# A change to a kernel

A Trainium2 kernel in raw Bass. Each change is traced through the code before it is run; then its result is given, and at the end why.

## The inputs

The reference program's inputs, by name, type and shape:

~~~text
x: float32 [4, 512, 512]
ctx_2048: float32 [4, 512, 512]
mask_1x1xSxS2_fc1: float32 [1, 1, 512, 512]
mask_Bx1xSxS2_ff1: float32 [4, 1, 512, 512]
mask_BxS2_bf1: bool [4, 512]
L0_xattn_ln1_s: float32 [512]
L0_xattn_ln1_b: float32 [512]
L0_xattn_w_qkv: float32 [512, 1536]
L0_xattn_b_qkv: float32 [1536]
L0_xattn_w_ao: float32 [512, 512]
L0_xattn_b_ao: float32 [512]
L0_xattn_ln2_s: float32 [512]
L0_xattn_ln2_b: float32 [512]
L0_xattn_w_q: float32 [512, 512]
L0_xattn_b_q: float32 [512]
L0_xattn_w_kv: float32 [512, 1024]
L0_xattn_b_kv: float32 [1024]
L0_xattn_w_co: float32 [512, 512]
L0_xattn_b_co: float32 [512]
L0_xattn_ln3_s: float32 [512]
L0_xattn_ln3_b: float32 [512]
L0_xattn_w1: float32 [512, 2048]
L0_xattn_b1: float32 [2048]
L0_xattn_w2: float32 [2048, 512]
L0_xattn_b2: float32 [512]
L1_xattn_ln1_w: float32 [512]
L1_xattn_ln1_b: float32 [512]
L1_xattn_q_w: float32 [512, 512]
L1_xattn_q_b: float32 [512]
L1_xattn_k_w: float32 [512, 512]
L1_xattn_k_b: float32 [512]
L1_xattn_v_w: float32 [512, 512]
L1_xattn_v_b: float32 [512]
L1_xattn_cproj_w: float32 [512, 512]
L1_xattn_cproj_b: float32 [512]
L1_xattn_ln2_w: float32 [512]
L1_xattn_ln2_b: float32 [512]
L1_xattn_fc_w: float32 [512, 2048]
L1_xattn_fc_b: float32 [2048]
L1_xattn_proj_w: float32 [2048, 512]
L1_xattn_proj_b: float32 [512]
~~~

## The kernel

This version passes the check below. Parts that the changes do not touch are left out, as marked.

~~~python
import concourse.bass as bass
from concourse import mybir
from contextlib import ExitStack
P = 128
B, S, D = 4, 512, 512
HEADS, HD = 16, 32
HID = 4 * D
KT = D // P
TT = S // P
G = P // HD
NG = HEADS // G
EPS = 1e-5
SCALE = HD ** -0.5
MASKED = 1.7014118346046923e38
ITEMS = NG * TT * G
S_BANKS, T_BANKS, U_RING, PT_RING = 2, 2, 4, 5
LAG_T = 3
LAG_AV = LAG_T + 2
LAG_NORM = LAG_AV + KT + 1
STEPS = ITEMS + LAG_NORM + 1
UP = HID // 2 // P
SLOTS = 4
# ... lines 23 to 28 stand in the diff
V_AT = [ITEMS + at for at in (3, 5, 9, 10)]
# ... lines 30 to 36 stand in the diff
        return
    engine.wait_ge(sem, value)
def alone(engine, held):
    engine.sem_inc(held, 1)
class Phase:
    pass
class Counts:
# ... lines 44 to 47 left out
    def add(self, name, n):
        self.at[name] = self[name] + n
def xattn_program(nc, ins, out):
# ... lines 51 to 67 left out
        ph = Phase()
        ph.kind, ph.src, ph.dst, ph.weights = kind, src, dst, weights
        ph.ln, ph.bq, ph.bk, ph.bv, ph.out_bias = ln, bq, bk, bv, bo
        ph.attention, ph.cross = True, kind != "self"
        ph.tiles = 2 * TT if ph.cross else TT
        ph.pro_jobs = ph.tiles + 2 + TT
        ph.resid_src = src
        phases.append(ph)
    def mlp_phase(half, src, resid_src, dst, weights, ln, b1, b2):
        ph = Phase()
        ph.kind, ph.src, ph.resid_src, ph.dst, ph.weights = "mlp", src, resid_src, dst, weights
        ph.ln, ph.b1, ph.half, ph.out_bias = ln, b1, half, b2
        ph.attention, ph.cross = False, False
        ph.tiles = TT
        ph.pro_jobs = TT
# ... lines 83 to 105 left out
    for ph in phases:
        names = list(ph.ln) + ([ph.bq[0], ph.bk[0], ph.bv[0]] if ph.attention else [ph.b1])
        for name in names:
            if name not in vec_at:
                vec_at[name] = vec_cols
# ... lines 111 to 118 stand in the diff
        ph.nxt = phases[index + 1] if index + 1 < len(phases) else None
        ph.base = {k: counts[k] for k in names}
        ph.job0, ph.dfree0 = job, dfree
        nxt_jobs = ph.nxt.pro_jobs if ph.nxt else 0
        if ph.attention:
            ph.jobs = 2 * (NG - 1) + ph.pro_jobs + TT
            ph.dfrees = ph.jobs
            counts.add("item", B * ITEMS)
            counts.add("tentry", B * (ITEMS + NG))
            counts.add("group", B * NG)
            counts.add("qk", B * NG)
            counts.add("enc", B * TT * ph.cross)
            counts.add("mask", {"self": TT, "cross": B * TT, "keys": B}[ph.kind])
        else:
            ph.jobs = UP + TT + TT
            ph.dfrees = 2 * TT
            counts.add("afree", B * UP)
            counts.add("h", B * UP)
        job += B * ph.jobs - ph.pro_jobs + nxt_jobs
        dfree += B * ph.dfrees - ph.pro_jobs + nxt_jobs
# ... lines 139 to 146 stand in the diff
    ctx = ExitStack()
    with ctx:
        def sb(name, shape, dt=f32):
            return ctx.enter_context(nc.sbuf_tensor(name, shape, dt))
        def sem(name):
            return ctx.enter_context(nc.semaphore(name))
        w_hi = sb("w_hi", [P, SLOTS, KT, D], f32r)
        w_lo = sb("w_lo", [P, SLOTS, KT, D], f32r)
        xin = sb("xin", [P, 2, D])
# ... lines 156 to 159 left out
        q_stack = sb("q_stack", [P, 2, G, S], f32r)
        k_stack = sb("k_stack", [P, 2, G, S], f32r)
# ... lines 162 to 176 left out
        mask = sb("mask", [P, TT, S])
        maskadd = sb("maskadd", [P, TT, S])
        mask_u8 = mask[:, TT - 1, 0:P].bitcast(u8)
        res = sb("res", [P, 2, D])
        y32_of = {True: res[:, :, :].rearrange("p s (k q) -> p s k q", q=P),
                  False: mask[:, 0:2, :].rearrange("p s (k q) -> p s k q", q=P)}
        obias = sb("obias", [P, D])
# ... lines 184 to 213 left out
        job_done = sem("job_done")
        job_freed = sem("job_freed")
# ... lines 216 to 226 left out
        rspread_done = sem("rspread_done")
        ctx_done = sem("ctx_done")
        ctx_hi_done = sem("ctx_hi_done")
# ... lines 230 to 238 stand in the diff
            return t[bass.ds(b * S + tt * P, P), :]
        def vec(name, c):
            return vecs[:, vec_at[name] + c:vec_at[name] + c + 1]
        def t_entry(n):
            j = n // (TT * G)
            return n + sum(1 for jj in range(NG) if n > rb_item(jj))
        def rb_item(j):
            return min((j + 1) * TT * G - 1 + LAG_AV - LAG_T, ITEMS - 1)
        def rb_entry(j):
            return rb_item(j) + j + 1
        def rb_step(j):
            return (j + 1) * TT * G - 1 + LAG_AV
# ... lines 251 to 267 stand in the diff
            return ([("up", m) for m in range(UP)] + pro[0:2] + [("down", 0), ("down", 1)] + pro[2:4]
                    + [("down", 2), ("down", 3)] + pro[4:] + tail)
        def mlp_freed(ph, b, order, l):
# ... lines 271 to 273 left out
            if order[l][0] == "up":
                return True, b * UP + (ph.base["afree"] + l + 1)
            return False, d0 + (ph.dfree0 + sum(1 for kind, _ in order[:l + 1] if kind != "up"))
        def raw_of(ph, piece):
            shared = ph.index and phases[ph.index - 1].attention and piece < 3 * KT
            return (w_raw_qk if shared else w_raw)[:, piece % RAW, :]
        @block.sync
        def _(sp):
            def load_tile(to, tile, rep, before):
                ph, b = to
                if before is not None:
                    sp.wait_ge(job_done, rep + before)
                    alone(sp, sp_held)
                s = tile % 2
                src = ph.src if tile < TT else ctx_in
                sp.dma_start(xin[:, s, :], dram_rows(src, b, tile % TT)).then_inc(x_loaded[s], 16)
            def stack(ph, b, j, which, freed):
                st = (q_stack, k_stack)[which]
                sp.wait_ge(job_freed, freed)
                alone(sp, sp_held)
                places = ((0, qk_hi), (1, qk_lo), (2, qk_hi)) if which == 0 else ((0, qk_hi), (1, qk_hi), (2, qk_lo))
                for g in range(G):
                    for r, part in places:
# ... lines 297 to 315 stand in the diff
            def load_out_bias(ph):
                sp.dma_start(obias[:, :], ins[ph.out_bias].rearrange("(a n) -> a n", a=1).broadcast_to([P, D]))\
                    .then_inc(bias_loaded, 16)
            def load_mask(to, qt):
                sp.dma_start(mask[:, qt, :], dram_rows(mask_shared if to[0].kind == "self" else mask_batch, to[1], qt))\
# ... lines 321 to 341 stand in the diff
                        if n == LOAD_AT[tile]:
                            load_tile(to, tile, rep, None if tile < 2 else kp + tile - 1)
                    for qt in range(TT):
                        if to[0].kind == "cross" and n == group3 + G * qt + 5:
                            sp.wait_ge(scores_read, b * ITEMS + (ph.base["item"] + group3 + G * (qt + 1)))
                            alone(sp, sp_held)
                            load_mask(to, qt)
                    if to[0].kind == "keys" and n == group3 + 5:
                        sp.wait_ge(mask_done, b + (ph.base["mask"] + 1))
                        alone(sp, sp_held)
                        load_keys(to)
# ... lines 353 to 365 stand in the diff
                def freed(job):
                    return mlp_freed(ph, b, order, order.index(job))[1]
                def tile(t):
                    load_tile(to, t, rep, None if t < 2 else k + order.index(("tile", t - 2)) + 1)
                sp.wait_ge(job_done, rep + (k + 1))
                alone(sp, sp_held)
# ... lines 372 to 376 left out
                load_res(ph, b, 0)
                load_res(ph, b, 1)
# ... lines 379 to 381 left out
                store(ph, b, 0, freed(("down", 0)))
# ... lines 383 to 396 left out
            first = phases[0]
# ... lines 398 to 413 left out
        def _(pool):
# ... lines 415 to 419 left out
            def weight_low(ph, piece):
                slot, kt = divmod(piece, KT)
                pool.wait_ge(w_hi_done, ph.base["weight"] + piece + 1)
                nc.gpsimd.tensor_tensor(w_lo[:, slot, kt, :], raw_of(ph, piece), w_hi[:, slot, kt, :].bitcast(f32),
                                        ALU.subtract).then_inc(w_lo_done, 1)
            def ln_power(ph, b, t):
                n = b * TT + (ph.base["tile_ln"] + t + 1)
                pool.wait_ge(ln_mom, n)
                alone(pool, pool_held)
                nc.gpsimd.tensor_scalar(rstd[:, t % 2, 0:1], moments[:, t % 2, 1:2], EPS, None, ALU.add).then_inc(ln_eps, 1)
                pool.wait_ge(ln_eps, n)
                nc.gpsimd.tensor_tensor(rstd[:, t % 2, 1:2], rstd[:, t % 2, 0:1], minus_half[:, :], ALU.pow).then_inc(ln_rstd, 1)
            def y_low(ph, b, t, y32):
                pool.wait_ge(y_hi_done, b * TT + (ph.base["tile_ln"] + t + 1))
                nc.gpsimd.tensor_tensor(yT_lo[:, :, t * P:(t + 1) * P], y32[:, t % 2, :, :],
                                        yT_hi[:, :, t * P:(t + 1) * P].bitcast(f32), ALU.subtract).then_inc(y_lo_done, 1)
            def spread(ph, b, j):
                group = b * NG + (ph.base["group"] + j)
                pool.wait_ge(rinv_done, group + 1)
                ge(pool, ctx_lo_done, group)
                if ph.index == 0 and j == 0:
                    pool.wait_ge(vec_turned, 1)
                alone(pool, pool_held)
# ... lines 443 to 453 stand in the diff
                        if n == LN_AT[t] + 3:
                            y_low(*to, t, y32_of[True])
                    for j in range(NG):
                        if n == rb_step(j) - 1:
# ... lines 458 to 466 stand in the diff
                fresh = to and to[0] is not ph
                if to:
                    ln_power(*to, 0)
# ... lines 470 to 488 left out
            first = phases[0]
# ... lines 490 to 496 left out
            for ph in phases:
                if ph.out_bias:
                    pool.wait_ge(bias_loaded, 16 * (ph.base["bias"] + 1))
                bodies(pool, ph, attention_body if ph.attention else mlp_body)
        @block.tensor
        def _(pe):
# ... lines 503 to 507 left out
            def bank_free(ph, rep, k):
                ge(pe, job_freed, rep + (k - 1 + freed_dd(ph)))
            def transposes(k, slot):
# ... lines 511 to 513 left out
                ins_.then_inc(job_done, 1)
            def ln_job(ph, b, t, k):
                pe.wait_ge(ln_norm, b * TT + (ph.base["tile_ln"] + t + 1))
                transposes(k, t % 2)
            def enc_job(ph, b, t, k):
                s = t % 2
                pe.wait_ge(x_loaded[s], 16 * (b * (ph.tiles // 2) + (ph.base[f"x{s}"] + TT // 2 + t // 2 + 1)))
                transposes(k, s)
            def weights_ready(ph, slot):
                pe.wait_ge(w_lo_done, ph.base["weight"] + KT * (slot + 1))
            def y_ready(ph, b):
                pe.wait_ge(y_lo_done, b * TT + (ph.base["tile_ln"] + TT))
# ... lines 526 to 530 left out
            def v_job(ph, tt, k):
                hi, lo = (encT_hi, encT_lo) if ph.cross else (yT_hi, yT_lo)
                t = slice(tt * P, (tt + 1) * P)
                for kt in range(KT):
                    last = three(job_bank_of(k)[:, :], (hi[:, kt, t], lo[:, kt, t]),
                                 (w_hi[:, 2, kt, :], w_lo[:, 2, kt, :]), kt == 0, kt == KT - 1)
                last.then_inc(job_done, 1)
            def qk_job(ph, j, which, k, parts=range(KT)):
                for kt in parts:
                    last = qk_part(ph, j, which, k, kt)
                    if kt == KT - 1:
                        last.then_inc(job_done, 1)
# ... lines 543 to 547 left out
            def scores(ph, b, n):
                j, r = divmod(n, TT * G)
                qt, g = divmod(r, G)
                group = b * NG + (ph.base["qk"] + j)
                if r == 0:
                    for which in range(2):
                        pe.wait_ge(stacked[which], 16 * 3 * G * (group + 1))
                if n >= S_BANKS:
                    done = rowmin_done if ph.kind == "keys" else scores_read
                    pe.wait_ge(done, b * ITEMS + (ph.base["item"] + n - S_BANKS + 1))
                mm(score_bank[n % S_BANKS][:, :], q_stack[0:3 * HD, j % 2, g, qt * P:(qt + 1) * P],
                   k_stack[0:3 * HD, j % 2, g, :], start=True, stop=True).then_inc(scores_done, 1)
            def trans_bank_free(ph, b, e):
                if e >= T_BANKS:
                    pe.wait_ge(trans_read, b * (ITEMS + NG) + (ph.base["tentry"] + e - T_BANKS + 1))
            def transpose_item(ph, b, n):
                e = t_entry(n)
                pe.wait_ge(exp_done, b * ITEMS + (ph.base["item"] + n + 1))
                trans_bank_free(ph, b, e)
                for kt in range(KT):
                    last = nc.tensor.transpose(trans_bank[e % T_BANKS][:, kt * P:(kt + 1) * P],
                                               probs[:, n % U_RING, kt * P:(kt + 1) * P], ident[:, :])
                last.then_inc(trans_done, 1)
            def values(ph, b, step, rep, k):
                for kt in range(KT):
# ... lines 573 to 577 left out
                    if kt == 0:
                        if m == 0:
                            pe.wait_ge(job_freed, rep + (k + freed_dd(ph)))
                        if r == 0 and j >= 2:
                            pe.wait_ge(ctx_done, b * NG + (ph.base["group"] + j - 1))
                        pe.wait_ge(trans_read, b * (ITEMS + NG) + (ph.base["tentry"] + t_entry(m) + 1))
                    product = mm(av_bank[j % 2][HD * g:HD * (g + 1), qt * P:(qt + 1) * P],
                                 v_sb[:, kt, j * P + HD * g:j * P + HD * (g + 1)], pT[:, m % PT_RING, kt, :],
                                 start=kt == 0, stop=kt == KT - 1)
                    if kt == KT - 1:
                        product.then_inc(av_done, 1)
            def reciprocals(ph, b, j):
                e = rb_entry(j)
                pe.wait_ge(rspread_done, b * NG + (ph.base["group"] + j + 1))
                trans_bank_free(ph, b, e)
                for qt in range(TT):
# ... lines 594 to 610 stand in the diff
                    if n < ITEMS:
                        scores(ph, b, n)
                    if 0 <= n - LAG_T < ITEMS:
                        transpose_item(ph, b, n - LAG_T)
                    values(ph, b, n, rep, k)
# ... lines 616 to 627 stand in the diff
                                        y_ready(*to)
                                    else:
                                        pe.wait_ge(job_freed, rep + (kp + to[0].tiles + dd))
                                    if to[0] is not ph:
                                        weights_ready(to[0], which)
                                bank_free(ph, rep, kq)
                            if jj < NG:
                                qk_job(ph, jj, which, kq, parts)
                            else:
                                qk_job(to[0], 0, which, kq, parts)
                    for tile in range(to[0].tiles):
                        if n == TILE_AT[tile]:
                            bank_free(ph, rep, kp + tile)
                            prologue_tile(*to, tile, kp + tile)
                    for tt in range(TT):
                        if to[0].attention and n == V_AT[tt]:
                            if to[0] is not ph:
                                weights_ready(to[0], 2)
# ... lines 646 to 656 stand in the diff
                y_ready(ph, b)
                for l, (kind, n) in enumerate(order):
                    by_act, freed = mlp_freed(ph, b, order, l - 2)
                    pe.wait_ge(job_freed_act if by_act else job_freed, freed)
                    if kind == "up":
                        if n % KT == 0:
                            weights_ready(ph, n // KT)
                        c = slice((n % KT) * P, (n % KT + 1) * P)
                        for kt in range(KT):
                            end = three(job_bank_of(k + l)[:, :], (w_hi[:, n // KT, kt, c], w_lo[:, n // KT, kt, c]),
                                        (yT_hi[:, kt, :], yT_lo[:, kt, :]), kt == 0, kt == KT - 1)
                        end.then_inc(job_done, 1)
                    elif kind == "tile":
                        prologue_tile(*to, n, k + l)
                    elif kind == "down":
# ... lines 672 to 679 left out
                        end.then_inc(job_done, 1)
# ... lines 681 to 683 left out
                    else:
                        if n == 0:
                            y_ready(*to)
                        if n == 1:
                            pe.wait_ge(job_freed, mlp_freed(ph, b, order, order.index(("tile", to[0].tiles - 1)))[1])
# ... lines 689 to 693 left out
            first = phases[0]
# ... lines 695 to 708 left out
        def _(dve):
            def ln_moments(ph, b, t):
                s = t % 2
                n = b * TT + (ph.base["tile_ln"] + t + 1)
                dve.wait_ge(x_loaded[s], 16 * (b * (ph.tiles // 2) + (ph.base[f"x{s}"] + t // 2 + 1)))
                nc.vector.bn_stats(stats[:, s, :], xin[:, s, :]).then_inc(ln_stats, 1)
# ... lines 715 to 717 left out
            def ln_normalise(ph, b, t):
                s = t % 2
                dve.wait_ge(ln_rstd, b * TT + (ph.base["tile_ln"] + t + 1))
                nc.vector.tensor_scalar(xin[:, s, :], xin[:, s, :], moments[:, s, 0:1], rstd[:, s, 1:2],
                                        ALU.subtract, ALU.mult).then_inc(ln_norm, 1)
            def ln_scale(ph, b, t, done, bank_, y32):
                dve.wait_ge(job_done, done)
                if t >= 2:
                    dve.wait_ge(y_lo_done, b * TT + (ph.base["tile_ln"] + t - 1))
# ... lines 727 to 729 left out
                op.then_inc(job_freed, 1)
            def enc_low(ph, b, t, k):
                dve.wait_ge(enc_hi_done, b * TT + (ph.base["enc"] + t + 1))
                ts = slice(t * P, (t + 1) * P)
                nc.vector.tensor_tensor(encT_lo[:, :, ts], job_bank_of(k)[:, :].rearrange("p (k q) -> p k q", q=P),
                                        encT_hi[:, :, ts].bitcast(f32), ALU.subtract).then_inc(job_freed, 1)
            def qk_low(ph, b, j, which, k):
                name, c = (ph.bq, ph.bk)[which]
                dve.wait_ge(qk_hi_done, 2 * (b * NG + (ph.base["qk"] + j)) + (which + 1))
                nc.vector.scalar_tensor_tensor(out=qk_lo[:, which, :], in0=job_bank_of(k)[:, :], scalar=vec(name, c + j),
                                               in1=qk_hi[:, which, :].bitcast(f32), op0=ALU.add, op1=ALU.subtract)\
                    .then_inc(job_freed, 1)
            def v_copy(tt, rep, k, reader=None):
                dve.wait_ge(job_done, rep + (k + 1))
                if reader:
                    dve.wait_ge(av_done, reader[1] * ITEMS + (reader[0].base["item"] + ITEMS))
                nc.vector.tensor_copy(v_sb[:, tt, :], job_bank_of(k)[:, :]).then_inc(job_freed, 1)
            def front(ph, b, n):
                item = b * ITEMS + ph.base["item"]
                m_done = ph.base["mask"]
                qt = n // G % TT
                if ph.kind == "keys":
                    if n >= ITEMS:
                        return
                    dve.wait_ge(scores_done, item + (n + 1))
                    if n >= U_RING:
                        dve.wait_ge(trans_done, b * (ITEMS + NG) + (ph.base["tentry"] + t_entry(n - U_RING) + 1))
                    if n == 0:
                        dve.wait_ge(w_lo_done, ph.base["weight"] + PIECES)
# ... lines 759 to 764 left out
                if n < ITEMS:
                    dve.wait_ge(scores_done, item + (n + 1))
                    if n >= U_RING:
                        dve.wait_ge(trans_done, b * (ITEMS + NG) + (ph.base["tentry"] + t_entry(n - U_RING) + 1))
                    if n == 0:
                        dve.wait_ge(w_lo_done, ph.base["weight"] + PIECES)
                        dve.wait_ge(mask_done, m_done + TT if ph.kind == "self" else b * TT + (m_done + TT))
                    if n >= 1:
                        dve.wait_ge(scores_read, item + n)
# ... lines 774 to 776 left out
                if 1 <= n <= ITEMS:
                    m = n - 1
                    if n == ITEMS:
                        dve.wait_ge(scores_read, item + ITEMS)
                        alone(dve, dve_held)
                    nc.vector.tensor_tensor_reduce(out=probs[:, m % U_RING, :], in0=probs[:, m % U_RING, :],
                                                   in1=maskadd[:, m // G % TT, :], scale=1.0, scalar=3.0e38,
                                                   op0=ALU.add, op1=ALU.min, accum_out=rowmin[:, m:m + 1])\
                        .then_inc(rowmin_done, 1)
            def invert(ph, b, j):
                dve.wait_ge(exp_done, b * ITEMS + (ph.base["item"] + (j + 1) * TT * G))
                if j >= 1:
                    dve.wait_ge(rspread_done, b * NG + (ph.base["group"] + j))
                nc.vector.reciprocal(rinv[:, :], rowsum[:, j * TT * G:(j + 1) * TT * G]).then_inc(rinv_done, 1)
            def normalise(ph, b, j):
                dve.wait_ge(trans_read, b * (ITEMS + NG) + (ph.base["tentry"] + rb_entry(j) + 1))
                dve.wait_ge(av_done, b * ITEMS + (ph.base["item"] + TT * G * (j + 1)))
                nc.vector.tensor_tensor(ctx32[:, :], av_bank[j % 2][:, :], ctx32[:, :], ALU.mult).then_inc(ctx_done, 1)
            def ctx_low(ph, b, j):
                name, c = ph.bv
                dve.wait_ge(ctx_hi_done, b * NG + (ph.base["group"] + j + 1))
                nc.vector.scalar_tensor_tensor(out=ctxT_lo[:, j, :], in0=ctx32[:, :], scalar=vec(name, c + j),
# ... lines 799 to 811 stand in the diff
                    .then_inc(mask_done, 1)
            def keys_part(to):
                dve.wait_ge(mask_loaded[TT - 1], 16 * (to[1] + (to[0].base["mask"] // TT + 1)))
                nc.vector.tensor_scalar(maskadd[:, 0, :], mask_u8, 1.0, MASKED, ALU.subtract, ALU.mult)\
                    .then_inc(mask_done, 1)
            def hidden_low(ph, b, m):
# ... lines 818 to 834 stand in the diff
                        if n == rb_step(jj) - 2:
                            invert(ph, b, jj)
                        if n == norm_step(jj):
                            normalise(ph, b, jj)
                        if n == norm_step(jj) + 1:
                            ctx_low(ph, b, jj)
                    for t in range(TT):
                        if n == LN_AT[t]:
                            ln_moments(*to, t)
                        if n == LN_AT[t] + 1:
                            ln_normalise(*to, t)
                        if n == LN_AT[t] + 3:
                            ln_scale(*to, t, rep + (kp + t + 1), job_bank_of(kp + t), y32_of[True])
                        if to[0].cross and n == TILE_AT[TT + t] + 1:
                            enc_low(*to, t, kp + TT + t)
                        if to[0].kind == "cross" and n == group3 + G * t + 9:
                            dve.wait_ge(rowmin_done, b * ITEMS + (ph.base["item"] + group3 + G * (t + 1)))
                            mask_part(to, t)
                    if to[0].kind == "keys" and n == ITEMS:
                        dve.wait_ge(rowmin_done, b * ITEMS + (ph.base["item"] + ITEMS))
                        keys_part(to)
# ... lines 856 to 864 stand in the diff
                def place(job):
                    return k + order.index(job)
                def down(tt):
                    kk = place(("down", tt))
                    add_residual(ph, b, tt, rep + (kk + 1), kk)
# ... lines 870 to 899 left out
            first = phases[0]
# ... lines 901 to 913 left out
        def _(act):
            def y_high(ph, b, t, freed, y32):
                act.wait_ge(job_freed, freed)
                nc.scalar.activation(yT_hi[:, :, t * P:(t + 1) * P], y32[:, t % 2, :, :], ACT.Copy).then_inc(y_hi_done, 1)
            def enc_high(ph, b, t, rep, k):
                act.wait_ge(job_done, rep + (k + 1))
# ... lines 920 to 922 left out
            def qk_high(ph, b, j, which, rep, k):
                name, c = (ph.bq, ph.bk)[which]
                act.wait_ge(job_done, rep + (k + 1))
                ge(act, stacked[which], 16 * 3 * G * (b * NG + (ph.base["qk"] + j)))
                nc.scalar.activation(qk_hi[:, which, :], job_bank_of(k)[:, :], ACT.Identity, bias=vec(name, c + j))\
                    .then_inc(qk_hi_done, 1)
            def exponent(ph, b, n):
                act.wait_ge(rowmin_done, b * ITEMS + (ph.base["item"] + n + 1))
                nc.scalar.activation(probs[:, n % U_RING, :], probs[:, n % U_RING, :], ACT.Exp, bias=rowmin[:, n:n + 1],
                                     scale=-1.0, accum_out=rowsum[:, n:n + 1]).then_inc(exp_done, 1)
            def copy_item(ph, b, n):
                e = t_entry(n)
                act.wait_ge(trans_done, b * (ITEMS + NG) + (ph.base["tentry"] + e + 1))
                if n >= PT_RING:
                    act.wait_ge(av_done, b * ITEMS + (ph.base["item"] + n - PT_RING + 1))
                nc.scalar.activation(pT[:, n % PT_RING, :, :].rearrange("p k q -> p (k q)"), trans_bank[e % T_BANKS][:, :],
                                     ACT.Copy).then_inc(trans_read, 1)
            def copy_reciprocals(ph, b, j):
                e = rb_entry(j)
                act.wait_ge(trans_done, b * (ITEMS + NG) + (ph.base["tentry"] + e + 1))
                if j >= 1:
                    act.wait_ge(ctx_lo_done, b * NG + (ph.base["group"] + j))
                nc.scalar.activation(ctx32[:, :], trans_bank[e % T_BANKS][:, :], ACT.Copy).then_inc(trans_read, 1)
            def ctx_high(ph, b, j):
                name, c = ph.bv
                act.wait_ge(ctx_done, b * NG + (ph.base["group"] + j + 1))
                nc.scalar.activation(ctxT_hi[:, j, :], ctx32[:, :], ACT.Identity, bias=vec(name, c + j))\
                    .then_inc(ctx_hi_done, 1)
            def weight_fetch(ph, piece):
                slot, kt = divmod(piece, KT)
                if piece >= RAW:
                    act.wait_ge(w_lo_done, ph.base["weight"] + piece - RAW + 1)
                act.dma_start(raw_of(ph, piece), ph.weights[slot](kt)).then_inc(w_loaded[piece % RAW], 16)
            def weight_high(ph, piece, upto):
                slot, kt = divmod(piece, KT)
                if piece + RAW - 1 < upto:
                    weight_fetch(ph, piece + RAW - 1)
                act.wait_ge(w_loaded[piece % RAW], 16 * ((ph.base["weight"] + piece) // RAW + 1))
                nc.scalar.activation(w_hi[:, slot, kt, :], raw_of(ph, piece), ACT.Copy).then_inc(w_hi_done, 1)
            def weight_run(ph, first, upto):
                for piece in range(first, min(first + RAW - 1, upto)):
# ... lines 964 to 970 stand in the diff
                group3 = ITEMS - TT * G
                fresh = to[0] is not ph
                for n in range(STEPS):
                    j, i = divmod(n, TT * G)
                    m = n - LAG_T - 1
                    if 0 <= m < ITEMS:
                        copy_item(ph, b, m)
                    if 1 <= n <= ITEMS:
                        exponent(ph, b, n - 1)
                    for jj in range(NG):
                        if n == rb_step(jj) + 1:
                            copy_reciprocals(ph, b, jj)
                        if n == norm_step(jj):
                            ctx_high(ph, b, jj)
                    if fresh and n == PREFETCH:
                        act.wait_ge(job_done, rep + kp)
                        for which in range(2):
                            act.wait_ge(stacked[which], 16 * 3 * G * (ph.base["qk"] + B * NG))
                        for piece in range(RAW - 1):
                            weight_fetch(to[0], piece)
                    if fresh and 0 <= n - PREFETCH < 3 * KT:
                        weight_high(to[0], n - PREFETCH, 3 * KT)
                    for which in range(2):
                        for jj in range(1, NG):
                            if n == qk_at(jj, which)[-1] + 1:
                                qk_high(ph, b, jj, which, rep, k + 2 * (jj - 1) + which)
                        if to[0].attention and n == qk_at(NG, which)[-1] + 1:
                            if fresh:
                                act.wait_ge(w_lo_done, to[0].base["weight"] + 3 * KT)
                            qk_high(*to, 0, which, rep, kp + to[0].tiles + which)
                    for t in range(TT):
                        if n == LN_AT[t] + 3:
                            y_high(*to, t, rep + (kp + t + 1 + dd), y32_of[True])
# ... lines 1004 to 1010 stand in the diff
                order = mlp_order(to)
                fresh = to and to[0] is not ph
                def hidden_high(m):
                    act.wait_ge(job_freed_act, b * UP + (ph.base["afree"] + m + 1))
                    nc.scalar.activation(hT_hi[:, m, :], h32[:, m % 3, :, :].rearrange("p k q -> p (k q)"), ACT.Copy)\
                        .then_inc(h_hi_done, 1)
                for m in range(UP):
                    act.wait_ge(job_done, rep + (k + m + 1))
                    if m >= 3:
                        act.wait_ge(h_lo_done, b * UP + (ph.base["h"] + m - 2))
                    nc.scalar.activation(h32[:, m % 3, :, :].rearrange("p k q -> p (k q)"), job_bank_of(k + m)[:, :],
                                         ACT.Gelu_apprx_tanh, bias=vec(ph.b1, ph.half * UP + m)).then_inc(job_freed_act, 1)
# ... lines 1023 to 1031 left out
                if fresh:
# ... lines 1033 to 1035 left out
                    act.wait_ge(job_done, rep + (k + order.index(("down", 3)) + 1))
# ... lines 1037 to 1041 left out
            first = phases[0]
# ... lines 1043 to 1073 left out
~~~

## The check

Each version is built for the chip and then run in the instruction-level simulator with its race detector on. The run must end, and the outputs must be finite and agree with the reference within bounds. A version can fail by a data race, a semaphore race, a deadlock, NaN or inf, wrong values, a read of memory that it has not written, or a refusal by the build. The simulator fills memory that was never written with NaN and refuses most reads of bytes that still belong to an earlier tile.

## Change 1, to the kernel above

~~~diff
--- before.py
+++ after.py
@@ -23,6 +23,7 @@
 RAW = 4
 PIECES = SLOTS * KT
 PREFETCH = (NG - 1) * TT * G - 4
+OUT_AT = [5 + part * 11 // 16 for part in range(TT * KT)]
 LN_AT = [36 + 3 * t for t in range(TT)]
 TILE_AT = [at + 2 for at in LN_AT] + [49, 51, 54, 56]
 LOAD_AT = [LN_AT[0] - 2] * 2 + [TILE_AT[t - 2] + 1 for t in range(2, 2 * TT)]
@@ -30,7 +31,7 @@
 def qk_at(j, which):
     if j == 1:
         return [2 * which + part // 2 for part in range(KT)]
-    first = TT * G * (j - 1) - 6 if j < NG else ITEMS - 7
+    first = {2: 16, 3: 26, NG: ITEMS - 7}[j]
     return [first + KT * which + part for part in range(KT)]
 def ge(engine, sem, value):
     if isinstance(value, int) and value <= 0:
@@ -111,8 +112,8 @@
                 vec_names.append(name)
                 vec_cols += ins[name].shape[0] // P
     counts = Counts()
-    names = ("afree", "x0", "x1", "tile_ln", "item", "tentry", "group", "qk", "enc", "res0", "res1",
-             "store0", "store1", "bias", "mask", "weight", "h")
+    names = ("afree", "x0", "x1", "tile_ln", "item", "tentry", "group", "qk", "enc", "res0", "res1", "res2", "res3",
+             "store0", "store1", "store2", "store3", "bias", "mask", "weight", "h")
     job, dfree = phases[0].pro_jobs, phases[0].pro_jobs
     for index, ph in enumerate(phases):
         ph.index = index
@@ -139,8 +140,10 @@
         counts.add("tile_ln", B * TT)
         for s in range(2):
             counts.add(f"x{s}", B * ph.tiles // 2)
-            counts.add(f"res{s}", B * TT // 2)
-            counts.add(f"store{s}", B * TT // 2)
+        ph.res_slots = TT if ph.attention else 2
+        for s in range(ph.res_slots):
+            counts.add(f"res{s}", B * TT // ph.res_slots)
+            counts.add(f"store{s}", B * TT // ph.res_slots)
         if ph.out_bias:
             counts.add("bias", 1)
         counts.add("weight", PIECES)
@@ -230,9 +233,9 @@
         ctx_lo_done = sem("ctx_lo_done")
         h_hi_done = sem("h_hi_done")
         h_lo_done = sem("h_lo_done")
-        res_loaded = [sem(f"res_loaded{i}") for i in range(2)]
+        res_loaded = [sem(f"res_loaded{i}") for i in range(TT)]
         res_biased = sem("res_biased")
-        stored = [sem(f"stored{i}") for i in range(2)]
+        stored = [sem(f"stored{i}") for i in range(TT)]
         dve_held, pool_held, sp_held = sem("dve_held"), sem("pool_held"), sem("sp_held")
         block = ctx.enter_context(nc.Block())
         def dram_rows(t, b, tt):
@@ -251,17 +254,33 @@
         def norm_step(j):
             return (j + 1) * TT * G - 1 + LAG_NORM
         def bodies(engine, ph, body):
-            with engine.Fori(0, B - 1) as b:
-                body(ph, b, (ph, b + 1))
-            body(ph, B - 1, (ph.nxt, 0) if ph.nxt else None)
+            last = (ph.nxt, 0) if ph.nxt else None
+            if ph.attention:
+                body(ph, 0, (ph, 1), False)
+                with engine.Fori(1, B - 1) as b:
+                    body(ph, b, (ph, b + 1), True)
+                body(ph, B - 1, last, True)
+            else:
+                with engine.Fori(0, B - 1) as b:
+                    body(ph, b, (ph, b + 1))
+                body(ph, B - 1, last)
         def job_bank_of(k):
             return job_bank[k % 2]
-        def start(ph, b):
-            return b * ph.jobs, ph.job0
+        def start(ph, b, prev=False):
+            return b * ph.jobs, ph.job0 - TT * prev
+        def qk_place(k, prev, j, which):
+            return k + 2 * (j - 1) + which + TT * (prev and j > 1)
+        def pro_place(k, prev):
+            return k + 2 * (NG - 1) + TT * prev
+        def res_tile(ph, tt):
+            return res[:, tt, :] if tt < 2 else xin[:, tt - 2, :] if ph.attention else res[:, tt - 2, :]
+        def res_count(ph, b, tt, what, done):
+            slots = ph.res_slots
+            return 16 * (b * (TT // slots) + (ph.base[f"{what}{tt % slots}"] + tt // slots + done))
         def freed_dd(ph):
             return ph.dfree0 - ph.job0
-        def out_place(k, to):
-            return k + 2 * (NG - 1) + (to[0].pro_jobs if to else 0)
+        def out_place(k, to, prev):
+            return pro_place(k, prev) + (to[0].pro_jobs if to else 0)
         def mlp_order(to):
             pro = [("tile", t) for t in range(to[0].tiles)] if to else []
             tail = [("qk", w) for w in range(2)] + [("v", t) for t in range(TT)] if to and to[0].attention else []
@@ -297,19 +316,21 @@
                         sp.dma_start(st[HD * r:HD * (r + 1), j % 2, g, :].bitcast(f32),
                                      part[HD * g:HD * (g + 1), which, :].bitcast(f32)).then_inc(stacked[which], 16)
             def load_res(ph, b, tt):
-                s = tt % 2
-                if tt >= 2:
-                    sp.wait_ge(stored[s], 16 * (b * (TT // 2) + (ph.base[f"store{s}"] + tt // 2)))
+                s = tt % ph.res_slots
+                if tt >= ph.res_slots:
+                    sp.wait_ge(stored[s], res_count(ph, b, tt, "store", 0))
                     alone(sp, sp_held)
-                sp.dma_start(res[:, s, :], dram_rows(ph.resid_src, b, tt)).then_inc(res_loaded[s], 16)
+                sp.dma_start(res_tile(ph, tt), dram_rows(ph.resid_src, b, tt)).then_inc(res_loaded[s], 16)
             def store(ph, b, tt, freed):
                 sp.wait_ge(job_freed, freed)
                 alone(sp, sp_held)
-                sp.dma_start(dram_rows(ph.dst, b, tt), res[:, tt % 2, :]).then_inc(stored[tt % 2], 16)
+                sp.dma_start(dram_rows(ph.dst, b, tt), res_tile(ph, tt)).then_inc(stored[tt % ph.res_slots], 16)
+            def all_stored(ph, b):
+                for s in range(ph.res_slots):
+                    sp.wait_ge(stored[s], res_count(ph, b, TT - ph.res_slots + s, "store", 1))
+                    alone(sp, sp_held)
             def body_end(ph, b, to):
-                for s in range(2):
-                    sp.wait_ge(stored[s], 16 * (b * (TT // 2) + (ph.base[f"store{s}"] + TT // 2)))
-                    alone(sp, sp_held)
+                all_stored(ph, b)
                 if to and to[0] is not ph and to[0].out_bias:
                     sp.wait_ge(res_biased, to[0].base["bias"] * B * TT)
                     load_out_bias(to[0])
@@ -321,21 +342,25 @@
                     .then_inc(mask_loaded[qt], 16)
             def load_keys(to):
                 sp.dma_start(mask_u8, mask_keys[bass.ds(to[1], 1), :].broadcast_to([P, S])).then_inc(mask_loaded[TT - 1], 16)
-            def attention_body(ph, b, to):
-                rep, k = start(ph, b)
+            def attention_body(ph, b, to, prev):
+                rep, k = start(ph, b, prev)
                 dd = freed_dd(ph)
-                kp = k + 2 * (NG - 1)
-                ko = out_place(k, to)
+                kp = pro_place(k, prev)
+                ko = out_place(k, to, prev)
                 group3 = ITEMS - TT * G
                 for n in range(STEPS):
-                    j, i = divmod(n, TT * G)
+                    for tt in range(TT):
+                        if prev and n == OUT_AT[KT * tt + KT - 1] + 3:
+                            store(ph, b - 1, tt, rep + (k + 2 + tt + 1 + dd))
+                    if prev and n == LOAD_AT[0]:
+                        all_stored(ph, b - 1)
                     for which in range(2):
                         for jj in range(1, NG):
                             if n == qk_at(jj, which)[-1] + 2:
                                 if jj >= 2:
                                     sp.wait_ge(scores_done, b * ITEMS + (ph.base["item"] + TT * G * (jj - 1)))
                                     alone(sp, sp_held)
-                                stack(ph, b, jj, which, rep + (k + 2 * (jj - 1) + which + 1 + dd))
+                                stack(ph, b, jj, which, rep + (qk_place(k, prev, jj, which) + 1 + dd))
                         if to[0].attention and n == qk_at(NG, which)[-1] + 2:
                             stack(*to, 0, which, rep + (kp + to[0].tiles + which + 1 + dd))
                     for tile in range(to[0].tiles):
@@ -353,13 +378,14 @@
                     if n == group3 + 12:
                         sp.wait_ge(y_lo_done, to[1] * TT + (to[0].base["tile_ln"] + TT))
                         alone(sp, sp_held)
-                        load_res(ph, b, 0)
-                        load_res(ph, b, 1)
-                for tt in range(TT):
-                    store(ph, b, tt, rep + (ko + tt + 1 + dd))
-                    if tt + 2 < TT:
-                        load_res(ph, b, tt + 2)
-                body_end(ph, b, to)
+                        sp.wait_ge(job_done, rep + (kp + to[0].tiles))
+                        alone(sp, sp_held)
+                        for tt in range(TT):
+                            load_res(ph, b, tt)
+                if to[0] is not ph:
+                    for tt in range(TT):
+                        store(ph, b, tt, rep + (ko + tt + 1 + dd))
+                    body_end(ph, b, to)
             def mlp_body(ph, b, to):
                 rep, k = start(ph, b)
                 order = mlp_order(to)
@@ -443,11 +469,12 @@
                 nc.gpsimd.tensor_copy(rspread[:, :].rearrange("p (n d) -> p n d", d=HD),
                                       rinv[:, :].unsqueeze(2).broadcast_to([P, TT * G, HD])).then_inc(rspread_done, 1)
             def bias_res(ph, b, tt):
-                s = tt % 2
-                pool.wait_ge(res_loaded[s], 16 * (b * (TT // 2) + (ph.base[f"res{s}"] + tt // 2 + 1)))
-                nc.gpsimd.tensor_tensor(res[:, s, :], res[:, s, :], obias[:, :], ALU.add).then_inc(res_biased, 1)
-            def attention_body(ph, b, to):
+                pool.wait_ge(res_loaded[tt % ph.res_slots], res_count(ph, b, tt, "res", 1))
+                nc.gpsimd.tensor_tensor(res_tile(ph, tt), res_tile(ph, tt), obias[:, :], ALU.add).then_inc(res_biased, 1)
+            def attention_body(ph, b, to, prev):
                 for n in range(STEPS):
+                    if prev and n < TT:
+                        bias_res(ph, b - 1, n)
                     for t in range(TT):
                         if n == LN_AT[t]:
                             ln_power(*to, t)
@@ -458,9 +485,9 @@
                             spread(ph, b, j)
                     if to[0] is not ph and 0 <= n - PREFETCH < 3 * KT:
                         weight_low(to[0], n - PREFETCH)
-                for tt in range(TT):
-                    bias_res(ph, b, tt)
                 if to[0] is not ph:
+                    for tt in range(TT):
+                        bias_res(ph, b, tt)
                     for piece in range(3 * KT, PIECES):
                         weight_low(to[0], piece)
             def mlp_body(ph, b, to):
@@ -594,17 +621,22 @@
                     last = nc.tensor.transpose(trans_bank[e % T_BANKS][:, qt * P:(qt + 1) * P],
                                                rspread[:, qt * P:(qt + 1) * P], ident[:, :])
                 last.then_inc(trans_done, 1)
-            def out_job(ph, b, tt, rep, k):
-                bank_free(ph, rep, k)
+            def out_job(ph, b, tt, rep, k, parts=range(KT)):
+                if 0 in parts:
+                    bank_free(ph, rep, k)
+                    if tt == 0:
+                        weights_ready(ph, 3)
+                        pe.wait_ge(ctx_lo_done, b * NG + (ph.base["group"] + NG))
                 t = slice(tt * P, (tt + 1) * P)
-                for kt in range(KT):
+                for kt in parts:
                     last = three(job_bank_of(k)[:, :], (ctxT_hi[:, kt, t], ctxT_lo[:, kt, t]),
                                  (w_hi[:, 3, kt, :], w_lo[:, 3, kt, :]), kt == 0, kt == KT - 1)
-                last.then_inc(job_done, 1)
-            def attention_body(ph, b, to):
-                rep, k = start(ph, b)
+                    if kt == KT - 1:
+                        last.then_inc(job_done, 1)
+            def attention_body(ph, b, to, prev):
+                rep, k = start(ph, b, prev)
                 dd = freed_dd(ph)
-                kp = k + 2 * (NG - 1)
+                kp = pro_place(k, prev)
                 group3 = ITEMS - TT * G
                 for n in range(STEPS):
                     j, i = divmod(n, TT * G)
@@ -616,12 +648,16 @@
                     for jj in range(NG):
                         if n == rb_step(jj):
                             reciprocals(ph, b, jj)
+                    for tt in range(TT):
+                        parts = [kt for kt in range(KT) if n == OUT_AT[KT * tt + kt]]
+                        if prev and parts:
+                            out_job(ph, b - 1, tt, rep, k + 2 + tt, parts)
                     for jj in range(1, NG + 1):
                         for which in range(2):
                             parts = [part for part in range(KT) if n == qk_at(jj, which)[part]]
                             if not parts or (jj == NG and not to[0].attention):
                                 continue
-                            kq = k + 2 * (jj - 1) + which if jj < NG else kp + to[0].tiles + which
+                            kq = qk_place(k, prev, jj, which) if jj < NG else kp + to[0].tiles + which
                             if 0 in parts:
                                 if jj == NG:
                                     if which == 0:
@@ -646,11 +682,9 @@
                             kv = kp + to[0].tiles + 2 + tt
                             bank_free(ph, rep, kv)
                             v_job(to[0], tt, kv)
-                ko = out_place(k, to)
-                weights_ready(ph, 3)
-                pe.wait_ge(ctx_lo_done, b * NG + (ph.base["group"] + NG))
-                for tt in range(TT):
-                    out_job(ph, b, tt, rep, ko + tt)
+                if to[0] is not ph:
+                    for tt in range(TT):
+                        out_job(ph, b, tt, rep, out_place(k, to, prev) + tt)
             def mlp_body(ph, b, to):
                 rep, k = start(ph, b)
                 order = mlp_order(to)
@@ -799,13 +833,12 @@
                                                in1=ctxT_hi[:, j, :].bitcast(f32), op0=ALU.add, op1=ALU.subtract)\
                     .then_inc(ctx_lo_done, 1)
             def add_residual(ph, b, tt, done, k):
-                s = tt % 2
                 dve.wait_ge(job_done, done)
                 if ph.out_bias:
                     dve.wait_ge(res_biased, b * TT + (ph.base["bias"] * B * TT + tt + 1))
                 else:
-                    dve.wait_ge(res_loaded[s], 16 * (b * (TT // 2) + (ph.base[f"res{s}"] + tt // 2 + 1)))
-                nc.vector.tensor_tensor(res[:, s, :], job_bank_of(k)[:, :], res[:, s, :], ALU.add).then_inc(job_freed, 1)
+                    dve.wait_ge(res_loaded[tt % ph.res_slots], res_count(ph, b, tt, "res", 1))
+                nc.vector.tensor_tensor(res_tile(ph, tt), job_bank_of(k)[:, :], res_tile(ph, tt), ALU.add).then_inc(job_freed, 1)
             def mask_part(to, qt):
                 dve.wait_ge(mask_loaded[qt], 16 * (to[1] + (to[0].base["mask"] // TT + 1)))
                 nc.vector.tensor_scalar(maskadd[:, qt, :], mask[:, qt, :], 1.0, -10000.0, ALU.subtract, ALU.mult)\
@@ -818,17 +851,20 @@
                 dve.wait_ge(h_hi_done, b * UP + (ph.base["h"] + m + 1))
                 nc.vector.tensor_tensor(hT_lo[:, m, :], h32[:, m % 3, :, :].rearrange("p k q -> p (k q)"),
                                         hT_hi[:, m, :].bitcast(f32), ALU.subtract).then_inc(h_lo_done, 1)
-            def attention_body(ph, b, to):
-                rep, k = start(ph, b)
-                kp = k + 2 * (NG - 1)
+            def attention_body(ph, b, to, prev):
+                rep, k = start(ph, b, prev)
+                kp = pro_place(k, prev)
                 group3 = ITEMS - TT * G
                 for n in range(STEPS):
                     j, i = divmod(n, TT * G)
                     front(ph, b, n)
+                    for tt in range(TT):
+                        if prev and n == OUT_AT[KT * tt + KT - 1] + 2:
+                            add_residual(ph, b - 1, tt, rep + (k + 2 + tt + 1), k + 2 + tt)
                     for which in range(2):
                         for jj in range(1, NG):
                             if n == qk_at(jj, which)[-1] + 2:
-                                qk_low(ph, b, jj, which, k + 2 * (jj - 1) + which)
+                                qk_low(ph, b, jj, which, qk_place(k, prev, jj, which))
                         if to[0].attention and n == qk_at(NG, which)[-1] + 2:
                             qk_low(*to, 0, which, kp + to[0].tiles + which)
                     for jj in range(NG):
@@ -856,9 +892,10 @@
                     for tt in range(TT):
                         if to[0].attention and n == min(V_AT[tt] + 2, STEPS - 1):
                             v_copy(tt, rep, kp + to[0].tiles + 2 + tt, (ph, b))
-                ko = out_place(k, to)
-                for tt in range(TT):
-                    add_residual(ph, b, tt, rep + (ko + tt + 1), ko + tt)
+                if to[0] is not ph:
+                    ko = out_place(k, to, prev)
+                    for tt in range(TT):
+                        add_residual(ph, b, tt, rep + (ko + tt + 1), ko + tt)
             def mlp_body(ph, b, to):
                 rep, k = start(ph, b)
                 order = mlp_order(to)
@@ -964,7 +1001,7 @@
                     weight_fetch(ph, piece)
                 for piece in range(first, upto):
                     weight_high(ph, piece, upto)
-            def attention_body(ph, b, to):
+            def attention_body(ph, b, to, prev):
                 rep, k = start(ph, b)
                 kp = k + 2 * (NG - 1)
                 dd = freed_dd(ph)
@@ -1004,7 +1041,7 @@
                         if to[0].cross and n == TILE_AT[TT + t]:
                             enc_high(*to, t, rep, kp + TT + t)
                 if fresh:
-                    act.wait_ge(job_done, rep + (out_place(k, to) + TT))
+                    act.wait_ge(job_done, rep + (out_place(k, to, prev) + TT))
                     weight_run(to[0], 3 * KT, PIECES)
             def mlp_body(ph, b, to):
                 rep, k = start(ph, b)
~~~

### Trace

1. The hunks, in order.
 - Constants: `OUT_AT` is new. `qk_at` for j=2 starts at 16 (was 10), j=3 at 26 (unchanged), NG at `ITEMS - 7`.
 - Counts: res/store counters go to four slots for attention, two for mlp. `res_loaded` and `stored` become four semaphores each.
 - Helpers: `bodies` peels b=0 with `prev=False`. `start` subtracts TT when `prev`. `qk_place`, `pro_place`, `res_tile`, `res_count` and `out_place` are new or altered. `res_tile` puts tiles 2 and 3 in `xin`.
 - SP: `load_res`, `store`, `all_stored`, and an attention body that stores batch b-1 during batch b.
 - Pool: `bias_res` of b-1 at n<4. PE: `out_job` of b-1 spread over steps by `OUT_AT`. DVE: `add_residual` of b-1.
 - ACT: the signature gains `prev`, and the final wait passes `prev` to `out_place`. Its `start(ph, b)` and `kp` lines are context, unchanged.

2. Constants. D=512 gives KT=TT=4, G=4, NG=4, ITEMS=64. `OUT_AT[part] = 5 + part * 11 // 16` runs 5, 5, 6, 7 for tile 0 and ends with part 15 at 5+10=15. `qk_at(1, .)` gives 0,0,1,1 and 2,2,3,3. `qk_at(2, .)` gives 16..19 and 20..23, and `qk_at(3, .)` gives 26..29 and 30..33. Issue order on PE with `prev` is therefore two qk jobs for j=1, four out jobs, then qk j=2. `qk_place` says the same: k, k+1, out at k+2..k+5, then j=2 at k+2+4=k+6. PE numbering is consistent with itself.

3. Numbers for a self phase at index 0, taken as a sample. `pro_jobs` = 4+2+4 = 10, so job0=10, dfree0=10, dd=0, and `ph.jobs` = 6+10+4 = 20. Body 0 (`prev=False`) has rep=0, k=10: qk jobs 10..15, kp=16, prologue jobs 16..25. No out jobs run, since `to[0] is ph`. `job_done` ends at 26.
 Body 1 has rep=20 and k=10-4=6 on PE, so its first job is 26. That matches.

4. Body 0, new accesses. Does the four-tile residual load overwrite `xin` while it is still used? At n = group3+12 = 60, SP waits on `y_lo_done` and then on `job_done >= rep + (kp + to[0].tiles)` = 20, so jobs 16..19, the transposes of `xin`, are complete. The last `TILE_AT` for a self phase is 36+9+2=47, so these jobs are issued well before step 60. The LN reads precede those transposes through `ln_norm`. The `y_lo_done` wait covers `y32_of[True]`, which shares `res`. The overwrite closes at the `job_done` wait.

5. Does moving qk j=2 from 10 to 16 starve the scores? j=2 scores start at n=32, and the second stack is issued at step 23+2=25. Its wait is `scores_done >= item + 16`, met after step 15. On `qk_hi`/`qk_lo`, ACT keeps `stacked[which]` before rewriting. In body 0 ACT's k=10 and its places `k + 2*(jj-1) + which` equal `qk_place` with `prev` false. Body 0 closes.

6. Body 1, Pool. `bias_res(ph, b - 1, n)` at n=0..3 waits for `res_loaded[tt]` at `res_count(ph, b-1, tt, "res", 1)`. For b=1 that is 16*(base+1), raised by the load at step 60 of body 0. All three operands are in SBUF, so GpSimd's bar on PSUM does not touch the instruction. It closes.

7. Body 1, ACT. Unchanged lines: `rep, k = start(ph, b)` and `kp = k + 2 * (NG - 1)`. With the default `prev=False`, k=10 while SP, PE and DVE have k=6. Is that compensated? ACT's kp = 16; the others have `pro_place` = 6+6+4 = 16, so the prologue waits agree. For jj=2, ACT uses 10+2+which = 12+which, and `qk_place` gives 6+2+which+4 = 12+which. It agrees there too, and for jj=3.
 For jj=1 ACT uses 10+which, while PE makes the job at 6+which. The two differ by 4. Bank parity is equal, so the bank read would be right, but the wait value is not.

8. The jj=1 wait by hand. At n=2 ACT runs `exponent(ph, b, 1)`, then `qk_high(ph, b, 1, 0, rep, k + 0)`, which waits `act.wait_ge(job_done, rep + (k + 1))` = 20+11 = 31. The needed job, index 26, makes `job_done` 27. Reaching 31 needs jobs 26..30: two qk jobs and out tiles 0, 1, 2.

9. Can PE reach 31 while ACT stands there? Jobs 26 and 27 are issued at n=0..3, giving 28 at most. At n=5 PE first runs `transpose_item(ph, b, 2)`, which waits `exp_done` for item 2. That increment comes from `exponent(ph, b, 2)` on ACT at n=3, behind the blocked `qk_high`. PE's later instructions stand behind that wait, so no out job is issued.

10. Would the out job pass even without that transpose? `out_job(ph, 0, 0, rep, k + 2)` begins with `bank_free`: `job_freed >= 20 + (8 - 1 + 0)` = 27, so job 26 must be freed. Its freeing is `qk_low(ph, b, 1, 0, ...)` on DVE, which waits on `qk_hi_done`, the increment of the very `qk_high` that is blocked. This is a second cycle through the same wait.

11. Could another engine raise `job_done` or `exp_done`? In the printed lines `job_done` is incremented by PE jobs only and `exp_done` by ACT's `exponent` only. The Trainium skill's hang page names an unsatisfiable set of semaphore waits as a usual kernel-level cause, and this is one. The offset of 4 is TT, so it does not depend on the sample job0 of step 3; every attention phase has it at b=1.

12. Remaining place: the final ACT wait `rep + (out_place(k, to, prev) + TT)` with unshifted k. `out_place` adds TT for `prev`, so the wait exceeds the last out job's count by 4 in a fresh last body. If the next phase's remaining work needs ACT, this also hangs, but it lies later than b=1.

13. Weighing. Nothing in the body 0 steps or the first Pool steps of body 1 showed an unordered access. The certain fault, met first, is ACT's step 2 of the second batch: it waits for `job_done` four jobs too far, while PE waits for ACT's `exp_done` and DVE for `qk_hi_done`. No schedule avoids it. The forecast is a hang in the second batch of the first attention phase. The lines left out do not bear on it.

Verdict before the run: it deadlocks (chance of passing: 2 in 100).

### Result

The version deadlocked.

~~~text
DeadlockException: Deadlock detected!
simulate(): machine quiescent with 6 timeline(s) still parked — deadlock:
  Core 0: ACT waits for PE, PE waits for ACT.
  The program has branches, so an instruction said to be still to come may never run.
  Core 0: ACT is stuck at I-28490 (FusedRegOps, just before kernel.py:964): job_done (Sem126) is 28 and must be >= 31. PE I-4981 (Matmult, kernel.py:534) adds 1 on each pass of its loop, and PE is stuck in that loop at I-28388; 305 more instructions would add to it.
  Core 0: PE is stuck at I-28388 (FusedRegOps, just before kernel.py:595): exp_done (Sem135) is 66 and must be >= 67. ACT I-23373 (Activation, kernel.py:968) adds 1 on each pass of its loop, and ACT is stuck in that loop at I-28490; 511 more instructions would add to it.
  Core 0: PL is stuck at I-2763 (EventSemaphore, just before kernel.py:469): rinv_done (Sem139) is 4 and must be >= 5. DVE I-17745 (Reciprocal, kernel.py:824) would add 1, but comes 105 instructions after I-17568, where DVE is stuck; 31 more instructions would add to it.
  Core 0: DVE is stuck at I-17568 (TensorScalarPtr, kernel.py:773): qk_hi_done (Sem129) is 10 and must be >= 11. ACT I-23390 (Activation, kernel.py:964) would add 1, but comes 1 instruction after I-28490, where ACT is stuck; 61 more instructions would add to it.
  Core 0: SP is stuck at I-257 (EventSemaphore, just before kernel.py:316): job_freed (Sem127) is 26 and must be >= 27. DVE I-17568 (TensorScalarPtr, kernel.py:773) would add 1, but DVE is stuck at it; 241 more instructions would add to it.
~~~

## Trying a fix

Steps 7 to 10 found it: ACT is parked because `job_done` is 28 and must be >= 31; PE is parked because `exp_done` is 66 and must be >= 67. A repair must give ACT the shifted base and `qk_place`, which also cures step 12's final wait.

~~~diff
--- before.py
+++ after.py
@@ -1003,6 +1003,6 @@
                     weight_high(ph, piece, upto)
             def attention_body(ph, b, to, prev):
-                rep, k = start(ph, b)
-                kp = k + 2 * (NG - 1)
+                rep, k = start(ph, b, prev)
+                kp = pro_place(k, prev)
                 dd = freed_dd(ph)
                 group3 = ITEMS - TT * G
@@ -1031,5 +1031,5 @@
                         for jj in range(1, NG):
                             if n == qk_at(jj, which)[-1] + 1:
-                                qk_high(ph, b, jj, which, rep, k + 2 * (jj - 1) + which)
+                                qk_high(ph, b, jj, which, rep, qk_place(k, prev, jj, which))
                         if to[0].attention and n == qk_at(NG, which)[-1] + 1:
                             if fresh:
~~~

ACT's first `job_done` wait of body 1 becomes `job_done` >= 27, already met at 28; `kp` and the places for `jj` of 2 and 3 keep their values, and the final fresh wait loses its surplus TT. The later bodies now run for the first time, so a fault in the residual tiles kept in `xin` could surface. The loads wait for the transposes, and `all_stored` precedes the next tile loads, so a pass is likely. Chance of passing: 87 in 100.

The patched version passed the check.

The pass confirms that ACT now counts jobs as PE does; the patched version was not run on a chip. The patch cures the fault and adds no wait: all four residual tiles and the spread out jobs stay. Its `start` and `qk_place` edits were run only together, so neither is proven alone, nor is the effect on step 12's late wait. The printed lines show no other engine left on the old base. The word "must" before the patch is too strong: ACT could also keep its old base, with TT taken off its `jj` of 1 waits and off its final wait in the bodies with `prev`.

## Why change 1 failed

A wait on `job_done` must ask for at least the count that the needed job brings in PE's order, and for no count that PE can reach only after work that stands behind the wait, whichever engine waits; the rule comes from the code. Before the change ACT's lines were protected because every engine that numbers jobs took the same `start(ph, b)`, and a body's out jobs came after all its qk and prologue jobs, so none stood between the qk jobs of j=1 and j=2.

A chip would hang too (not run): the cycle is in the program's own waits.

The trace in hindsight. Steps 7 and 8 decided it, and step 9 closed the cycle; their numbers hold against the code and the message.

Step 9 has one false phrase: "at n=5 PE first runs `transpose_item(ph, b, 2)`". `scores(ph, b, n)` stands before it and is issued first; the transpose precedes the out job all the same.

The second cycle of step 10 agrees with the message's `job_freed`, but PE stopped before reaching that `bank_free`.

Step 12's late wait, 4 too high, is real in the failing code, though that run stopped before it. The patched version lacks it: k = 6 enters `out_place` through the repaired `start`.

Step 11 rests on printed lines for who raises `job_done`; the message names a PE matmul and an ACT activation. Its reach to every attention phase follows from the code; the failing run stopped in the first.

To carry over. When a change renumbers jobs for software pipelining across batches, recompute on every engine the semaphore value each wait names, in the first body that uses the new order and in the last, where other waits may run, and include the engine whose base lines the diff leaves as context.
